# A change to a kernel

A Trainium2 kernel in raw Bass. Each change is traced through the code before it is run; then its result is given, and at the end why.

## The inputs

From the reference program:

~~~python
kernel_name = 'mk_seq_postln_d2_jaxref_r8_7caa44'
~~~

The reference program's inputs, by name, type and shape:

~~~text
L0_attn_x: float32 [4, 512, 128]
L0_attn_W_qkv: float32 [128, 384]
L0_attn_b_qkv: float32 [384]
L0_attn_W_out: float32 [128, 128]
L0_attn_b_out: float32 [128]
L0_ffn_w_gate: float32 [16, 128]
L0_ffn_w1_e: float32 [16, 64, 128]
L0_ffn_w3_e: float32 [16, 64, 128]
L0_ffn_w2_e: float32 [16, 128, 64]
L0_ffn_w1_s: float32 [128, 128]
L0_ffn_w3_s: float32 [128, 128]
L0_ffn_w2_s: float32 [128, 128]
L1_attn_Wq: float32 [128, 128]
L1_attn_bq: float32 [128]
L1_attn_Wk: float32 [128, 128]
L1_attn_bk: float32 [128]
L1_attn_Wv: float32 [128, 128]
L1_attn_bv: float32 [128]
L1_attn_Wo: float32 [128, 128]
L1_attn_bo: float32 [128]
L1_attn_random_matrix: float32 [8, 32]
L1_ffn_W: float32 [128, 128]
L1_ffn_b: float32 [128]
L1_ffn_R: float32 [8, 128]
L1_ffn_A: float32 [8, 16, 128]
L1_ffn_B: float32 [8, 128, 16]
~~~

## The kernel

This version passes the check below. Parts that the changes do not touch are left out, as marked.

~~~python
from collections import defaultdict
from contextlib import ExitStack
import numpy as np
import concourse.bass as bass
from concourse import mybir
P = 128
F32 = mybir.dt.float32
BF16 = mybir.dt.bfloat16
ALU = mybir.AluOpType
ACT = mybir.ActivationFunctionType
X = mybir.AxisListType.X
NB, T, D = 4, 512, 128
NT = T // P
H, DH = 16, 8
HG = 4
NG = H // HG
GROUPS = NB * NG
UNITS = GROUPS * HG * NT
LOOK = 24
KROW = 9 * DH
SROW = KROW + 3
E0, F0, EP = 16, 64, 8
PAIRS = EP + 1
E1, R1 = 8, 16
M1 = 32
HV = DH + 1
KVC = HG * HV
LN_EPS = 1e-5
TWO_ONES = float(np.array([0x3F803F80], np.uint32).view(np.float32)[0])
EARLY = dict(w_kq=4 * D, b_rope=4, cos=T, sin=T, w_v=D, ident=P, bv_row=D)
LATE = dict(w_out=D, bout_row=D, wg=E0, w1s=D, w3s=D, w2s=D, reset16=NT * E0, reset8=NT * E1, w1=E0 * F0, w3=E0 * F0,
            w2=EP * D, wq=D, wk=D, bqk=2, rbd=H * M1 // 2, wv1=D, bv1_row=D, mask=KVC, wo1=D, bo1_row=D,
            lr=E1, la=E1 * R1, lw=D, lb=D, lb_row=D)
LATE_PARTS = (("w_out", "reset8"), ("w1", "w1"), ("w3", "w3"), ("w2", "w2"), ("wq", "lb_row"))
def columns(widths):
    at, out = 0, {}
    for name, n in widths.items():
        out[name] = (at, at + n)
        at += n
    return out, at
EARLY_AT, EARLY_N = columns(EARLY)
LATE_AT, LATE_N = columns(LATE)
TEMPLATE = ((5, "heads", 0), (6, "heads", 1), (7, "heads", 2), (8, "heads", 3), (10, "attnT", 0), (12, "proj", 0),
            (15, "norm0", 0), (18, "resT", 0), (19, "gate", 0), (27, "combine", 0),
            (52, "chunk", 0), (54, "norm1", 0), (58, "x2T", 0), (59, "kT", 0), (60, "qT", 0), (61, "V", 0),
            (62, "K", 0), (63, "Kv", 0), (64, "K", 1), (65, "Kv", 1), (66, "Q", 0), (67, "Qv", 0), (67, "KV", 0),
            (68, "Q", 1), (69, "Qv", 1), (71, "O", 0), (72, "O", 1), (75, "AT", 0), (77, "Y1", 0), (80, "norm2", 0),
            (83, "x3T", 0), (92, "lg", 0), (104, "ghT", 0), (106, "Y2", 0), (109, "norm3", 0), (110, "save", 0))
def walk_of_work():
    at = defaultdict(list)
    for b in range(NB):
        own, base = HG * NT * NG * b, HG * NT * NG * (b + 1)
        if b == 1:
            for off, kind, i in ((-22, "rope", 0), (-21, "rope", 1), (-20, "rope", 2), (-19, "rope", 3), (-10, "split", 0),
                                 (-4, "split", 1), (-3, "store", 0), (3, "store", 1), (8, "val", 0)):
                at[off].append((kind, b, i))
        if b >= 2:
            for off, kind, i in ((11, "rope", 0), (12, "rope", 1), (13, "rope", 2), (14, "rope", 3), (15, "val", 0),
                                 (16, "split", 0), (19, "split", 1), (20, "store", 0), (24, "store", 1)):
                at[own - 64 + off].append((kind, b, i))
        if b:
            for g in range(NG):
                at[own - 64 + 27 + 16 * g].append(("stacks", b, g))
        at[own + 20].append(("bout", b, 0))
        for off, kind, i in TEMPLATE:
            at[base + off].append((kind, b, i))
        for k in range(PAIRS):
            g = base + (23 + 3 * k if k else 20)
            at[g].append(("G", b, k))
            at[g + 1].append(("U", b, k))
            if k:
                at[g + 2].append(("D", b, k - 1))
                at[g + 2].append(("C", b, k))
        at[base + 51].append(("D", b, EP))
    for i, t in enumerate((1, 3, 8, 11, 13)):
        at[t].append(("late", 0, i))
    order = []
    for t in range(-LOOK, max(at) + 1):
        if 0 <= t < UNITS:
            order.append(("S", t, 0))
        u = t + LOOK
        if u < UNITS:
            order.append(("M", u, 0))
            if u % 16 == 15:
                order.append(("mx", u // 16, 0))
        if u % 16 == 2 and 16 <= u < UNITS + 16:
            order.append(("max", u // 16 - 1, 0))
        if t % 4 == 2 and 6 <= t <= UNITS + 2:
            order.append(("PV", t // 4 - 1, 0))
        if t % 16 == 3 and 16 < t < UNITS + 16:
            order.append(("OU", t // 16 - 1, 0))
        order += sorted(at[t], key=lambda s: s[0] not in ("G", "U", "C", "D"))
        order.append(("step", t, 0))
    return order
def program(nc, x_in, xT_in, early_in, late_in, sel_in, identb_in, stack_dram, out):
    with ExitStack() as ctx:
        def sb(name, shape, dt=F32):
            return ctx.enter_context(nc.sbuf_tensor(name, shape, dt))
        def sem(name):
            return ctx.enter_context(nc.semaphore(name))
# ... lines 101 to 107 left out
        xT = sb("xT", [P, NB * T])
        res = sb("res", [P, NB * NT, D])
# ... lines 110 to 112 left out
        QS = sb("QS", [P, H, T], BF16)
        KS = sb("KS", [P, H, T], BF16)
        VA = sb("VA", [P, 2, NT, H, HV])
        probs = sb("probs", [P, 2, HG, T])
        OU = sb("OU", [P, NG, T])
# ... lines 118 to 123 left out
        attnT = sb("attnT", [P, 2, T])
        stats = sb("stats", [P, NT, 6])
        mv = sb("mv", [P, NB, NT, 2])
        var = sb("var", [P, NB, NT])
        rstd = sb("rstd", [P, NB, NT])
        minus_half = sb("minus_half", [P, NT])
        warm = sb("warm", [P, 1])
        rt = sb("rt", [P, 20, NT * E0])
        cT = sb("cT", [3 * E0, NB, T], BF16)
        cparts = sb("cparts", [P, NT, 3 * E0], BF16)
        gate_s = sb("gate_s", [P, 2, T])
        hid = sb("hid", [P, 3, T])
        kT = sb("kT", [P, T])
        qT = sb("qT", [P, T])
        eneg = sb("eneg", [P, 2, T])
        KF = sb("KF", [P, NT, H * M1])
        QF = sb("QF", [P, NG, T])
        VK = sb("VK", [P, NT, H, HV])
        KVB = sb("KVB", [P, NG, KVC])
# ... lines 143 to 146 left out
        ghT = sb("ghT", [P, T])
        psum = ctx.enter_context(nc.psum_tensor("psum", [P, 8, 512], F32))
        ps = [psum[:, i, :] for i in range(8)]
        PVB, YB = 4, 5
        rope_ld, table_ld, early_ld, x_ld, res_ld, identb_ld, sel_ld, init_pool, init_dve = (
            sem(n) for n in ("rope_ld", "table_ld", "early_ld", "x_ld", "res_ld", "identb_ld", "sel_ld", "init_pool",
                             "init_dve"))
# ... lines 154 to 165 left out
        resT_done, x2T_done, x3T_done, kT_done, qT_done = (
            sem(n) for n in ("resT_done", "x2T_done", "x3T_done", "kT_done", "qT_done"))
        sum_done = [sem(f"sum_done{k}") for k in range(4)]
        stat_done = [sem(f"stat_done{k}") for k in range(4)]
        res_done = [sem(f"res_done{k}") for k in range(4)]
        bias_done = [sem(f"bias_done{k}") for k in range(4)]
        expneg_done, cparts_done, cT_done = (sem(n) for n in ("expneg_done", "cparts_done", "cT_done"))
        tanh_done, gated_done, prod_done, hid_done, down_done = (
            sem(n) for n in ("tanh_done", "gated_done", "prod_done", "hid_done", "down_done"))
        dve_chain, pool_chain, act_chain = (sem(n) for n in ("dve_chain", "pool_chain", "act_chain"))
        exp1_done, feat_done, vk_done, kvb_done = (sem(n) for n in ("exp1_done", "feat_done", "vk_done", "kvb_done"))
        lh_done, lsub_done, lexp_done, gh_done, ghT_done, stored = (
            sem(n) for n in ("lh_done", "lsub_done", "lexp_done", "gh_done", "ghT_done", "stored"))
        order = walk_of_work()
        prologue = [("rope", 0, m) for m in range(4)] + [("val", 0, 0)]
        ONE_BANK = ("rope", "val", "max", "heads", "attnT", "proj", "resT", "gate", "combine", "G", "U", "C", "x2T", "kT",
                    "qT", "V", "KV", "O", "AT", "Y1", "x3T", "ghT", "Y2")
        TWO_BANKS = {"K": ("Ka", "Kb"), "Q": ("Qa", "Qb"), "lg": ("lg", "lh")}
        UNCOUNTED = ("S", "M", "OU", "y")
        uses = [[] for _ in range(8)]
        spare, given = [5, 6, 7], 0
        for kind, b, i in prologue + order:
# ... lines 188 to 220 left out
        def bank_of(u):
            return ps[turn[u][0]]
        def wait_free(eng, u):
            bank, n = turn[u]
            if n:
                eng.wait_ge(*read_out(uses[bank][n - 1]))
        def wait_full(eng, u):
            bank, n = turn[u]
            eng.wait_ge(ps_full[bank], n + 1 - sum(v[0] in UNCOUNTED for v in uses[bank][:n]))
        def fullness(u):
            return ps_full[turn[u][0]]
        ADDED = {"proj": 0, "chunk": 1, "Y1": 2, "Y2": 3}
        sums = [(ADDED[kind], b) for kind, b, i in order if kind in ADDED]
        def z_of(k, b):
            return z[:, sums.index((k, b)) % 3, :, :]
        LATE_NEEDS = {k: i for i, (a, e) in enumerate(LATE_PARTS) for k in LATE if LATE_AT[a][0] <= LATE_AT[k][0] <= LATE_AT[e][0]}
        def wait_late(eng, name):
            eng.wait_ge(late_ld[LATE_NEEDS[name]], 16)
        block = ctx.enter_context(nc.Block())
        @block.sync
        def _(sp):
# ... lines 242 to 247 left out
            def store_group(b, i, g):
                src = parts[32 * g:32 * (g + 1), i, :, :]
                for n in range(3):
                    if i == 0:
                        dst = stack_dram[b, 0, g, 24 * n:24 * (n + 1)].rearrange("(p d) j t -> p (d j) t", p=3)
                    else:
                        dst = stack_dram[b, 1, g].rearrange("(p n d) j t -> p n (d j) t", p=3, n=3)[:, n]
                    sp.dma_start(dst.rearrange("p c t -> c p t"), src).then_inc(stack_st[g], 16)
            def load_group(b, g):
                sp.wait_ge(stack_st[g], 96 * (b + 1))
                if b:
                    sp.wait_ge(s_full, 64 * (b - 1) + 16 * (g + 1))
                else:
                    sp.wait_ge(init_pool, 2)
                for i in range(2):
                    dst = (KS, QS)[i][0:KROW, HG * g:HG * (g + 1), :].rearrange("r h t -> r (h t)")
                    sp.dma_start(dst, stack_dram[b, i, g].rearrange("r j t -> r (j t)")).then_inc(qk_ld[g], 16)
            def load_max(G):
                sp.wait_ge(maxp_done, G + 1)
                if G >= NG:
                    sp.wait_ge(s_full, 16 * (G - NG + 1))
                g = G % NG
                for i in range(3):
                    dst = QS[KROW + i:KROW + i + 1, HG * g:HG * (g + 1), :]
                    sp.dma_start(dst.rearrange("i h (q t) -> i (h q) t", q=NT), maxp[16 * i:16 * (i + 1), G % 2, :])\
                        .then_inc(maxrow_ld[G % 2], 16)
            sp.wait_ge(split_done[0], 3)
            store_group(0, 0, 0)
            sp.wait_ge(split_done[1], 3)
            store_group(0, 1, 0)
            for g in range(NG):
                if g + 1 < NG:
                    store_group(0, 0, g + 1)
                    store_group(0, 1, g + 1)
                load_group(0, g)
            sp.dma_start(xT[:, 2 * T:], xT_in[:, 2 * T:]).then_inc(x_ld, 16)
            sp.dma_start(res[:, :, :], x_in.rearrange("(n p) d -> p n d", p=P)).then_inc(res_ld, 16)
            for kind, b, i in order:
                if kind == "max":
# ... lines 287 to 298 left out
                if kind == "save":
                    sp.wait_ge(res_done[3], b + 1)
                    sp.dma_start(out[b * T:(b + 1) * T, :].rearrange("(n p) d -> p n d", p=P),
                                 res[:, b * NT:(b + 1) * NT, :]).then_inc(stored, 16)
            sp.wait_ge(stored, 16 * NB)
        @block.gpsimd
        def _(pool):
            G_ = nc.gpsimd
            n = [0]
            def link(ins):
                n[0] += 1
                ins.then_inc(pool_chain, 1)
                pool.wait_ge(pool_chain, n[0])
            def tt(o, a, b, op):
                return G_.tensor_tensor(out=o, in0=a, in1=b, op=op)
            def rope_split(b, i):
                v = rot[:, 2 * i, :]
                pool.wait_ge(rot_done, 4 * (b - 1) + 2 * i + 2)
                link(tt(v, v, c_["cos"], ALU.mult))
                link(tt(rot[:, 2 * i + 1, :], rot[:, 2 * i + 1, :], c_["sin"], ALU.mult))
                link(tt(v, v, rot[:, 2 * i + 1, :], ALU.add))
                for g in range(NG):
                    pool.wait_ge(stack_st[g], 96 * b)
                G_.tensor_scalar(parts[:, i, 0, :], v, 1.0, None, ALU.mult).then_inc(split_done[i], 1)
            def rest_split(b, i):
                v = rot[:, 2 * i, :]
                pool.wait_ge(split_done[i], 3 * b + 1)
                link(tt(v, v, parts[:, i, 0, :], ALU.subtract))
                G_.tensor_scalar(parts[:, i, 1, :], v, 1.0, None, ALU.mult).then_inc(split_done[i], 1)
                pool.wait_ge(split_done[i], 3 * b + 2)
                tt(parts[:, i, 2, :], v, parts[:, i, 1, :], ALU.subtract).then_inc(split_done[i], 1)
            def split_max(G):
                o = mpart[:, G % 2, :]
                v = negmax[:, G % 4, :]
                pool.wait_ge(sm_free, 16 * (G + 1))
                if G >= 2:
                    wait_full(pool, ("max", G - 2, 0))
                link(G_.tensor_scalar(o[:, 0:16], v, 1.0, None, ALU.mult))
                link(tt(mrest[:, :], v, o[:, 0:16], ALU.subtract))
                link(G_.tensor_scalar(o[:, 16:32], mrest[:, :], 1.0, None, ALU.mult))
                tt(o[:, 32:48], mrest[:, :], o[:, 16:32], ALU.subtract).then_inc(mpart_done, 1)
            def normalise(k, b):
                pool.wait_ge(stat_done[k], b + 1)
                link(G_.tensor_scalar(var[:, b, :], mv[:, b, :, 1], LN_EPS, None, ALU.add))
                link(tt(rstd[:, b, :], var[:, b, :], minus_half[:, :], ALU.pow))
                for t in range(NT):
                    ins = G_.tensor_scalar(res[:, b * NT + t, :], z_of(k, b)[:, t, :], mv[:, b, t, 0:1],
                                           rstd[:, b, t:t + 1], ALU.subtract, ALU.mult)
                ins.then_inc(res_done[k], 1)
            def add_row(name, k, b):
                v = res[:, b * NT:(b + 1) * NT, :]
                tt(v, v, c_[name].unsqueeze(1).to_broadcast([P, NT, D]), ALU.add).then_inc(bias_done[k], 1)
            G_.memset(minus_half[:, :], -0.5).then_inc(init_pool, 1)
            pool.wait_ge(init_pool, 1)
            G_.memset(KS[64:96, :, :].rearrange("p h t -> p (h t)").bitcast(F32), TWO_ONES).then_inc(init_pool, 1)
            pool.wait_ge(init_pool, 2)
            G_.memset(VA[:, :, :, :, DH:HV], 1.0).then_inc(init_pool, 1)
            G_.memset(VK[:, :, :, DH:HV], 1.0).then_inc(init_pool, 1)
            pool.wait_ge(init_pool, 4)
            pool.wait_ge(table_ld, 16)
            for kind, b, i in order:
                if kind == "mx":
                    split_max(b)
                if kind == "rope" and i % 2 == 1:
# ... lines 363 to 367 left out
                    wait_late(pool, "bout_row")
                    add_row("bout_row", 0, b)
                if kind in ("norm0", "norm1", "norm2", "norm3"):
                    normalise(int(kind[4]), b)
                if kind == "x2T":
                    pool.wait_ge(x2T_done, b + 1)
                    wait_late(pool, "bo1_row")
# ... lines 375 to 379 left out
        def _(pe):
            mm = nc.tensor.matmul
            tr = nc.tensor.transpose
            def scores_for_max(u):
                G, i = divmod(u, HG * NT)
                b, g = divmod(G, NG)
                h, qt = HG * g + i // NT, i % NT
                if i == 0:
                    pe.wait_ge(qk_ld[g], 32 * (b + 1))
                if u >= 2:
                    pe.wait_ge(sm_free, u - 1)
                mm(ps[2 + u % 2][:, :], QS[0:KROW, h, qt * P:(qt + 1) * P], KS[0:KROW, h, :],
                   start=True, stop=True).then_inc(sm_full, 1)
            def scores(t):
                n, j = divmod(t, HG)
                G, kt = divmod(n, NT)
                h = HG * (G % NG) + j
                if t % 16 == 0:
                    pe.wait_ge(maxrow_ld[G % 2], 48 * (G // 2 + 1))
                if t >= 2:
                    pe.wait_ge(exp_done, t - 1)
                mm(ps[t % 2][:, :], KS[0:SROW, h, kt * P:(kt + 1) * P], QS[0:SROW, h, :],
                   start=True, stop=True).then_inc(s_full, 1)
# ... lines 403 to 418 left out
            def features(b, i):
                for half, u in enumerate((("Ka", b, i), ("Kb", b, i))):
                    wait_free(pe, u)
                rows = (slice(0, 64), slice(64, 128))
                for t in range(2):
                    for half, u in enumerate((("Ka", b, i), ("Kb", b, i))):
                        k = slice((2 * i + t) * P, (2 * i + t + 1) * P)
                        ins = mm(bank_of(u)[:, t * 256:(t + 1) * 256], kT[rows[half], k], c_["rbd"][rows[half], :],
                                 start=True, stop=True, tile_position=(64 * half, 0))
                        if t == 1:
                            ins.then_inc(fullness(u), 1)
            def query_features(b, i):
                for half, u in enumerate((("Qa", b, i), ("Qb", b, i))):
                    wait_free(pe, u)
                rows = (slice(0, 64), slice(64, 128))
                for half, u in enumerate((("Qa", b, i), ("Qb", b, i))):
                    mm(bank_of(u)[:, :], c_["rbd"][rows[half], i * P:(i + 1) * P], qT[rows[half], :],
                       start=True, stop=True, tile_position=(64 * half, 0)).then_inc(fullness(u), 1)
            def down(b, k):
                pe.wait_ge(hid_done, PAIRS * b + k + 1)
                u = ("y", b, 0)
                if k == 0:
                    wait_free(pe, u)
                w2 = c_["w2"][:, (k - 1) * D:k * D] if k else c_["w2s"]
                for t in range(NT):
                    last_ = mm(bank_of(u)[:, t * D:(t + 1) * D], hid[:, (PAIRS * b + k) % 3, t * P:(t + 1) * P], w2,
                               start=(k == 0 and t == 0), stop=(k == EP and t == NT - 1), skip_group_check=True)
                last_.then_inc(down_done, 1)
            def one_bank(kind, b, i):
# ... lines 448 to 450 left out
                def tile_of(t):
                    return xT[:, b * T + t * P:b * T + (t + 1) * P]
                def cols(t, n_=P):
                    return o[:, t * n_:(t + 1) * n_]
# ... lines 455 to 480 left out
                if kind in ("resT", "x2T", "x3T"):
                    pe.wait_ge(res_done[("resT", "x2T", "x3T").index(kind)], b + 1)
                    for t in range(NT):
                        last_ = tr(cols(t), res[:, b * NT + t, :], ident)
                if kind == "gate":
                    pe.wait_ge(resT_done, b + 1)
                    for t in range(NT):
                        last_ = mm(cols(t, E0), tile_of(t), c_["wg"], start=True, stop=True)
# ... lines 489 to 492 left out
                if kind in ("G", "U"):
                    name = {"G": "w1", "U": "w3"}[kind]
                    wait_late(pe, name)
                    wt = c_[name][:, (i - 1) * 2 * F0:i * 2 * F0] if i else c_[name + "s"]
                    last_ = mm(o[:, :], wt, x, start=True, stop=True)
                if kind == "C":
                    if i == 1:
# ... lines 500 to 543 left out
            def logits(b):
                pe.wait_ge(x3T_done, b + 1)
                for kind, name, n_ in (("lg", "lr", E1), ("lh", "la", P)):
                    u = (kind, b, 0)
                    wait_free(pe, u)
                    for t in range(NT):
                        last_ = mm(bank_of(u)[:, t * n_:(t + 1) * n_], xT[:, b * T + t * P:b * T + (t + 1) * P], c_[name],
                                   start=True, stop=True)
                    last_.then_inc(fullness(u), 1)
# ... lines 553 to 579 left out
        def _(act):
            fn = nc.scalar.activation
            n = [0]
            def exps(t):
                n_, j = divmod(t, HG)
                act.wait_ge(s_full, t + 1)
                if n_ >= 2:
                    act.wait_ge(pv_done, n_ - 1)
                fn(probs[:, n_ % 2, j, :], ps[t % 2][:, :], ACT.Exp, scale=float(DH) ** -0.5).then_inc(exp_done, 1)
            def outputs(G):
                b, g = divmod(G, NG)
                act.wait_ge(pv_done, NT * (G + 1))
                if b and g == 0:
                    wait_full(act, ("heads", b - 1, 3))
                fn(OU[:, g, :], ps[PVB][:, :], ACT.Copy).then_inc(o_evac, 1)
            def exp_below_zero(kind, b, i):
                pair = ((kind + "a", b, i), (kind + "b", b, i))
                first = 8 * b + 4 * (kind == "Q") + 2 * i
                for half, u in enumerate(pair):
                    wait_full(act, u)
                    if first + half >= 2:
                        act.wait_ge(feat_done, first + half - 1)
                    fn(eneg[:, half, :], bank_of(u)[:, :], ACT.Relu, scale=-1.0).then_inc(act_chain, 1)
                    n[0] += 1
                for half, u in enumerate(pair):
                    act.wait_ge(act_chain, n[0] - 1 + half)
                    fn(eneg[:, half, :], eneg[:, half, :], ACT.Exp, scale=-1.0).then_inc(exp1_done, 1)
            act.wait_ge(init_pool, 1)
            fn(warm[:, :], minus_half[:, 0:1], ACT.Exp)
            for kind, b, i in order:
                u = (kind, b, i)
                if kind == "S":
                    exps(b)
                if kind == "OU":
                    outputs(b)
                if kind == "rope":
                    wait_full(act, u)
                    if b >= 2:
                        act.wait_ge(split_done[i // 2], 3 * b)
                    fn(rot[:, i, :], bank_of(u)[:, :], ACT.Identity, bias=c_["b_rope"][:, i:i + 1]).then_inc(rot_done, 1)
                if kind == "max":
                    wait_full(act, u)
                    if b >= 2:
                        act.wait_ge(maxrow_ld[b % 2], 48 * (b // 2))
                    fn(maxp[:, b % 2, :], bank_of(u)[0:48, 0:P], ACT.Copy).then_inc(maxp_done, 1)
                if kind == "attnT":
                    wait_full(act, u)
                    if b:
                        wait_full(act, ("proj", b - 1, 0))
                    fn(attnT[:, 0, :], bank_of(u)[:, :], ACT.Copy).then_inc(attnT_done, 1)
                if kind == "AT":
                    wait_full(act, u)
                    if b:
                        wait_full(act, ("Y1", b - 1, 0))
                    fn(attnT[:, 1, :], bank_of(u)[:, :], ACT.Copy).then_inc(attnT1_done, 1)
                if kind in ("resT", "x2T", "x3T"):
                    wait_full(act, u)
                    if kind == "x2T":
                        act.wait_ge(down_done, (b + 1) * PAIRS)
                    fn(xT[:, b * T:(b + 1) * T], bank_of(u)[:, :], ACT.Copy)\
                        .then_inc({"resT": resT_done, "x2T": x2T_done, "x3T": x3T_done}[kind], 1)
                if kind == "gate":
                    wait_full(act, u)
                    if b:
                        act.wait_ge(cparts_done, b)
                    fn(rt[:, 0, :], bank_of(u)[:, 0:NT * E0], ACT.Exp, scale=-1.0).then_inc(expneg_done, 1)
                if kind == "combine":
                    wait_full(act, u)
                    fn(cT[:, b, :], bank_of(u)[0:3 * E0, :], ACT.Copy).then_inc(cT_done, 1)
                if kind == "G":
                    at = PAIRS * b + i
                    wait_full(act, u)
                    if at >= 2:
                        act.wait_ge(hid_done, at - 1)
                    fn(gate_s[:, at % 2, :], bank_of(u)[:, :], ACT.Tanh, scale=0.5).then_inc(tanh_done, 1)
                if kind in ("kT", "qT"):
                    wait_full(act, u)
                    tile, done, col, user = (kT, kT_done, 0, ("Kb", b - 1, 1)) if kind == "kT" else \
                        (qT, qT_done, 1, ("Qb", b - 1, 1))
                    if b:
                        wait_full(act, user)
                    fn(tile[:, :], bank_of(u)[:, :], ACT.Identity, bias=c_["bqk"][:, col:col + 1]).then_inc(done, 1)
                if kind in ("K", "Q"):
                    exp_below_zero(kind, b, i)
                if kind == "lg":
                    act.wait_ge(lsub_done, b + 1)
                    if b:
                        act.wait_ge(gh_done, b)
                    fn(rl[:, 1, :], rl[:, 0, :], ACT.Exp).then_inc(lexp_done, 1)
                    wait_full(act, ("lh", b, 0))
                    if b:
                        wait_full(act, ("ghT", b - 1, 0))
                    fn(gh[:, :, :].rearrange("p n d -> p (n d)"), bank_of(("lh", b, 0))[:, :], ACT.Copy).then_inc(lh_done, 1)
                if kind == "ghT":
                    wait_full(act, u)
                    if b:
                        wait_full(act, ("Y2", b - 1, 0))
                    fn(ghT[:, :], bank_of(u)[:, :], ACT.Copy).then_inc(ghT_done, 1)
        @block.vector
        def _(dve):
            V = nc.vector
            n = [0]
            def link(ins):
                n[0] += 1
                ins.then_inc(dve_chain, 1)
                dve.wait_ge(dve_chain, n[0])
            def after(ins):
                n[0] += 1
                at = n[0]
                ins.then_inc(dve_chain, 1)
                yield
                dve.wait_ge(dve_chain, at)
            urgent, routing = [], []
            def step(count):
                for _ in range(count):
                    while urgent or routing:
                        chain = urgent or routing
                        if next(chain[0], "end") != "end":
                            break
                        chain.pop(0)
            def finish(everything=False):
                while urgent or everything and routing:
                    step(1)
            def tt(o, a, b, op):
                return V.tensor_tensor(out=o, in0=a, in1=b, op=op)
            def r3(k, e, tile=rt):
                return tile[:, k, 0:NT * e].rearrange("p (t e) -> p t e", e=e)
            def add_residual(k, b, y):
                dve.wait_ge(*((res_done[0] if k == 1 else bias_done[k]), b + 1))
                at = sums.index((k, b))
                if at >= 3:
                    k_, b_ = sums[at - 3]
                    dve.wait_ge(res_done[k_], b_ + 1)
                tt(z_of(k, b), y.rearrange("p (t d) -> p t d", d=D), res[:, b * NT:(b + 1) * NT, :], ALU.add)\
                    .then_inc(sum_done[k], 1)
            stats_used = []
            def statistics(k, b):
                dve.wait_ge(sum_done[k], b + 1)
                if stats_used:
                    dve.wait_ge(*stats_used[-1])
                stats_used.append((stat_done[k], b + 1))
                if k:
                    dve.wait_ge(res_done[k - 1], b + 1)
                for t in range(NT):
                    ins = V.bn_stats(stats[:, t, :], z_of(k, b)[:, t, :])
                    if t < NT - 1:
                        yield
                yield from after(ins)
                for t in range(NT):
                    ins = V.bn_aggr(mv[:, b, t, :], stats[:, t, :])
                ins.then_inc(stat_done[k], 1)
                yield
            def top(tile, vals, m8, k, e, at, reset):
                thr = m8[:, :, k - 1:k].to_broadcast([P, NT, e])
                gt, eq, inc, le = (r3(at + i, e, tile) for i in range(4))
                cnt = tile[:, at + 4, 0:NT]
                tt(eq, vals, thr, ALU.is_equal)
                yield from after(tt(gt, vals, thr, ALU.is_gt))
                V.tensor_tensor_scan(tile[:, at + 2, 0:NT * e], c_[reset], tile[:, at + 1, 0:NT * e], 0.0, ALU.mult, ALU.add)
                yield from after(V.reduce_sum(cnt, gt, X))
                yield from after(V.tensor_scalar(cnt, cnt, -1.0, float(k), ALU.mult, ALU.add))
                yield from after(tt(le, inc, cnt.unsqueeze(2).to_broadcast([P, NT, e]), ALU.is_le))
                yield from after(tt(eq, eq, le, ALU.mult))
                yield from after(tt(gt, gt, eq, ALU.add))
            def route(a):
                dve.wait_ge(expneg_done, a + 1)
                s = r3(1, E0)
                yield from after(V.tensor_scalar(rt[:, 0, :], rt[:, 0, :], 1.0, None, ALU.add))
                yield from after(V.reciprocal(rt[:, 1, :], rt[:, 0, :]))
                sg = rt[:, 1, :].rearrange("p (g e) -> p g e", e=4)
                pr = rt[:, 2:4, :].rearrange("p a n -> p (a n)")[:, 0:96].rearrange("p (g e) -> p g e", e=6)
                tt(pr[:, :, 0:3], sg[:, :, 0:3], sg[:, :, 1:4], ALU.add)
                tt(pr[:, :, 3:5], sg[:, :, 0:2], sg[:, :, 2:4], ALU.add)
                gs = r3(4, 8)
                V.memset(gs[:, :, 4:8], -1.0)
                yield from after(tt(pr[:, :, 5:6], sg[:, :, 0:1], sg[:, :, 3:4], ALU.add))
                yield from after(V.tensor_reduce(out=gs[:, :, 0:4], in_=pr.rearrange("p (t g) e -> p t g e", g=4), axis=X,
                                                 op=ALU.max))
                m8 = r3(5, 8)
                for t in range(NT):
                    ins = V.max(m8[:, t, :], gs[:, t, :])
                yield from after(ins)
                yield from top(rt, gs, m8, 2, 8, 6, "reset8")
                allow = r3(6, 8)[:, :, 0:4]
                am1 = r3(11, 4)
                V.tensor_scalar(am1, allow, -1.0, None, ALU.add)
                mk = rt[:, 12, :].rearrange("p (t g e) -> p t g e", g=4, e=4)
                s44 = rt[:, 1, :].rearrange("p (t g e) -> p t g e", g=4, e=4)
                yield from after(tt(mk, s44, allow.unsqueeze(3).to_broadcast([P, NT, 4, 4]), ALU.mult))
                yield from after(tt(mk, mk, am1.unsqueeze(3).to_broadcast([P, NT, 4, 4]), ALU.add))
                masked = r3(12, E0)
                for t in range(NT):
                    ins = V.max(m8[:, t, :], masked[:, t, :])
                yield from after(ins)
                yield from top(rt, masked, m8, 4, E0, 13, "reset16")
                w = r3(18, E0)
                yield from after(tt(w, s, r3(13, E0), ALU.mult))
                tot = rt[:, 19, 0:NT]
                yield from after(V.reduce_sum(tot, w, X))
                yield from after(V.tensor_scalar(tot, tot, 1e-6, None, ALU.add))
                yield from after(V.reciprocal(tot, tot))
                yield from after(tt(w, w, tot.unsqueeze(2).to_broadcast([P, NT, E0]), ALU.mult))
                if a:
                    wait_full(dve, ("combine", a - 1, 0))
                yield from after(V.tensor_copy(cparts[:, :, 0:E0], w))
                yield from after(tt(w, w, cparts[:, :, 0:E0], ALU.subtract))
                yield from after(V.tensor_copy(cparts[:, :, E0:2 * E0], w))
                tt(cparts[:, :, 2 * E0:], w, cparts[:, :, E0:2 * E0], ALU.subtract).then_inc(cparts_done, 1)
                yield
# ... lines 789 to 809 left out
            def reduce_scores(u):
                G, i = divmod(u, HG * NT)
                dve.wait_ge(sm_full, u + 1)
                if i == 0 and G >= 4:
                    dve.wait_ge(mpart_done, G - 3)
                V.tensor_reduce(out=negmax[:, G % 4, i:i + 1], in_=ps[2 + u % 2][:, :], axis=X, op=ALU.max,
                                negate=True).then_inc(sm_free, 1)
            def first_rope(u):
                m = u[2]
                wait_full(dve, u)
                if m == 0:
                    dve.wait_ge(table_ld, 16)
                V.scalar_tensor_tensor(out=rot[:, m, :], in0=bank_of(u)[:, :], scalar=c_["b_rope"][:, m:m + 1],
                                       in1=c_["cos"] if m % 2 == 0 else c_["sin"],
                                       op0=ALU.add, op1=ALU.mult).then_inc(rot0_done, 1)
                if m % 2:
                    dve.wait_ge(rot0_done, m + 1)
                    i = m // 2
                    v = rot[:, m - 1, :]
                    link(tt(v, v, rot[:, m, :], ALU.add))
                    V.tensor_copy(parts[:, i, 0, :], v).then_inc(split_done[i], 1)
                    dve.wait_ge(split_done[i], 1)
                    link(tt(v, v, parts[:, i, 0, :], ALU.subtract))
                    V.tensor_copy(parts[:, i, 1, :], v).then_inc(split_done[i], 1)
                    dve.wait_ge(split_done[i], 2)
                    tt(parts[:, i, 2, :], v, parts[:, i, 1, :], ALU.subtract).then_inc(split_done[i], 1)
            def new_values(b):
                u = ("val", b, 0)
                wait_full(dve, u)
                if b >= 2:
                    dve.wait_ge(pv_done, NG * NT * (b - 1))
                tt(VA[:, b % 2, :, :, 0:DH], bank_of(u)[:, :].rearrange("p (t h d) -> p t h d", t=NT, d=DH),
                   c_["bv_row"].rearrange("p (h d) -> p h d", d=DH).unsqueeze(1).to_broadcast([P, NT, H, DH]),
                   ALU.add).then_inc(v_done, 1)
            def gated(b, k):
                at = PAIRS * b + k
                h_ = gate_s[:, at % 2, :]
                dve.wait_ge(tanh_done, at + 1)
                V.scalar_tensor_tensor(out=h_, in0=h_, scalar=1.0, in1=bank_of(("G", b, k))[:, :],
                                       op0=ALU.add, op1=ALU.mult).then_inc(gated_done, 1)
                step(1)
                wait_full(dve, ("U", b, k))
                dve.wait_ge(gated_done, at + 1)
                if k:
                    tt(h_, h_, bank_of(("U", b, k))[:, :], ALU.mult).then_inc(prod_done, 1)
                else:
                    if at >= 3:
                        dve.wait_ge(down_done, at - 2)
                    V.scalar_tensor_tensor(out=hid[:, at % 3, :], in0=h_, scalar=0.5, in1=bank_of(("U", b, k))[:, :],
                                           op0=ALU.mult, op1=ALU.mult).then_inc(hid_done, 1)
            def weighed(b, k):
                at = PAIRS * b + k
                dve.wait_ge(prod_done, EP * b + k)
                wait_full(dve, ("C", b, k))
                if at >= 3:
                    dve.wait_ge(down_done, at - 2)
                tt(hid[:, at % 3, :], gate_s[:, at % 2, :], bank_of(("C", b, k))[:, :], ALU.mult).then_inc(hid_done, 1)
            def above_zero(kind, b, i):
                first = 8 * b + 4 * (kind == "Q") + 2 * i
                for half in range(2):
                    u = (kind + "ab"[half], b, i)
                    dve.wait_ge(exp1_done, first + half + 1)
                    if b and i == 0 and half == 0:
                        wait_full(dve, ("KV", b - 1, 0) if kind == "K" else ("O", b - 1, 1))
                    if kind == "K":
                        o = KF[:, 2 * i:2 * i + 2, half * 256:(half + 1) * 256]
                        e, v = (a.rearrange("p (t f) -> p t f", t=2) for a in (eneg[:, half, :], bank_of(u)))
                    else:
                        o, e, v = QF[:, 2 * half + i, :], eneg[:, half, :], bank_of(u)[:, :]
                    V.scalar_tensor_tensor(out=o, in0=v, scalar=0.0, in1=e, op0=ALU.max, op1=ALU.add)\
                        .then_inc(feat_done, 1)
                    step(1)
            V.memset(ps[PVB][:, :], 0.0).then_inc(init_dve, 1)
            for s in prologue:
                if s[0] == "rope":
                    first_rope(s)
                else:
                    dve.wait_ge(early_ld, 16)
                    new_values(0)
            for kind, b, i in order:
                u = (kind, b, i)
                if kind == "M":
                    reduce_scores(b)
                if kind == "step":
                    step(6 if routing else 3)
                if kind == "val":
                    new_values(b)
                if kind == "heads":
                    wait_full(dve, u)
                    if b and i == 0:
                        wait_full(dve, ("attnT", b - 1, 0))
                    v = bank_of(u)[:, :].rearrange("p (h c) -> p h c", c=32)
                    link(V.reciprocal(rden[:, i, :], v[:, :, DH]))
                    tt(attn[:, 0, i, :].rearrange("p (h d) -> p h d", d=DH), v[:, :, 0:DH],
                       rden[:, i, :].unsqueeze(2).to_broadcast([P, H, DH]), ALU.mult).then_inc(attn_done, 1)
                if kind in ("proj", "Y1", "Y2"):
                    wait_full(dve, u)
# ... lines 907 to 909 left out
                    dve.wait_ge(down_done, (b + 1) * PAIRS)
                    add_residual(1, b, ps[YB][:, :])
                    urgent.append(statistics(1, b))
                if kind in ("norm0", "norm1", "norm2", "norm3", "combine", "ghT"):
                    finish(kind in ("combine", "ghT"))
                if kind == "gate":
                    wait_late(dve, "reset16")
                    routing.append(route(b))
# ... lines 918 to 921 left out
                if kind == "V":
                    wait_full(dve, u)
                    if b:
                        wait_full(dve, ("KV", b - 1, 0))
                    wait_late(dve, "bv1_row")
                    tt(VK[:, :, :, 0:DH], bank_of(u)[:, :].rearrange("p (t h d) -> p t h d", t=NT, d=DH),
# ... lines 928 to 954 left out
def rows(v):
    return np.broadcast_to(np.asarray(v)[None, :], (P, v.shape[0]))
def kernel(**inputs):
# ... lines 958 to 965 left out
    order, partner = head * DH + d, head * DH + (d + DH // 2) % DH
# ... lines 967 to 983 left out
    def reset(e):
        v = np.ones((P, NT, e), np.float32)
        v[:, :, 0] = 0.0
        return v.reshape(P, NT * e)
# ... lines 988 to 1007 left out
    args = [nc.dram_tensor(k, v.shape, mybir.dt.from_np(v.dtype), kind="ExternalInput").ap() for k, v in arrays.items()]
    stack_dram = nc.dram_tensor("stack_dram", (NB, 2, NG, KROW, HG, T), BF16, kind="Internal").ap()
    out = nc.dram_tensor("out_y", (NB * T, D), F32, kind="ExternalOutput").ap()
# ... lines 1011 to 1014 left out
~~~

## The check

Each version is built for the chip and then run in the instruction-level simulator with its race detector on. The run must end, and the outputs must be finite and agree with the reference within bounds. A version can fail by a data race, a semaphore race, a deadlock, NaN or inf, wrong values, a read of memory that it has not written, or a refusal by the build. The simulator fills memory that was never written with NaN and refuses most reads of bytes that still belong to an earlier tile.

## Change 1, to the kernel above

~~~diff
--- before.py
+++ after.py
@@ -40,38 +40,37 @@
     return out, at
 EARLY_AT, EARLY_N = columns(EARLY)
 LATE_AT, LATE_N = columns(LATE)
-TEMPLATE = ((5, "heads", 0), (6, "heads", 1), (7, "heads", 2), (8, "heads", 3), (10, "attnT", 0), (12, "proj", 0),
-            (15, "norm0", 0), (18, "resT", 0), (19, "gate", 0), (27, "combine", 0),
-            (52, "chunk", 0), (54, "norm1", 0), (58, "x2T", 0), (59, "kT", 0), (60, "qT", 0), (61, "V", 0),
-            (62, "K", 0), (63, "Kv", 0), (64, "K", 1), (65, "Kv", 1), (66, "Q", 0), (67, "Qv", 0), (67, "KV", 0),
-            (68, "Q", 1), (69, "Qv", 1), (71, "O", 0), (72, "O", 1), (75, "AT", 0), (77, "Y1", 0), (80, "norm2", 0),
-            (83, "x3T", 0), (92, "lg", 0), (104, "ghT", 0), (106, "Y2", 0), (109, "norm3", 0), (110, "save", 0))
+GATES = 5
+TEMPLATE = ((5, "heads", 0), (7, "heads", 1), (10, "heads", 2), (11, "heads", 3), (13, "attnT", 0), (14, "proj", 0),
+            (17, "norm0", 0), (20, "resT", 0), (21, "gate", 0), (33, "combine", 0),
+            (58, "chunk", 0), (60, "norm1", 0), (62, "x2T", 0), (63, "kT", 0), (64, "qT", 0), (65, "V", 0),
+            (66, "K", 0), (67, "Kv", 0), (68, "K", 1), (69, "Kv", 1), (70, "Q", 0), (71, "Qv", 0), (72, "KV", 0),
+            (73, "Q", 1), (74, "Qv", 1), (76, "O", 0), (78, "O", 1), (80, "AT", 0), (82, "Y1", 0), (85, "norm2", 0),
+            (88, "x3T", 0), (95, "lg", 0), (110, "ghT", 0), (112, "Y2", 0), (115, "norm3", 0), (118, "save", 0))
 def walk_of_work():
     at = defaultdict(list)
     for b in range(NB):
         own, base = HG * NT * NG * b, HG * NT * NG * (b + 1)
+        if b >= 2:
+            for off, kind, i in ((25, "rope", 0), (26, "rope", 1), (27, "rope", 2), (28, "rope", 3), (34, "split", 0),
+                                 (38, "store", 0), (41, "split", 1), (46, "store", 1)):
+                at[own - 128 + off].append((kind, b, i))
+            at[own - 64 + 15].append(("val", b, 0))
         if b == 1:
-            for off, kind, i in ((-22, "rope", 0), (-21, "rope", 1), (-20, "rope", 2), (-19, "rope", 3), (-10, "split", 0),
-                                 (-4, "split", 1), (-3, "store", 0), (3, "store", 1), (8, "val", 0)):
+            for off, kind, i in ((-18, "split", 0), (-14, "split", 1), (-13, "store", 0), (-3, "store", 1), (8, "val", 0)):
                 at[off].append((kind, b, i))
-        if b >= 2:
-            for off, kind, i in ((11, "rope", 0), (12, "rope", 1), (13, "rope", 2), (14, "rope", 3), (15, "val", 0),
-                                 (16, "split", 0), (19, "split", 1), (20, "store", 0), (24, "store", 1)):
-                at[own - 64 + off].append((kind, b, i))
         if b:
             for g in range(NG):
-                at[own - 64 + 27 + 16 * g].append(("stacks", b, g))
+                at[own - 64 + 17 + 16 * g].append(("stacks", b, g))
         at[own + 20].append(("bout", b, 0))
         for off, kind, i in TEMPLATE:
             at[base + off].append((kind, b, i))
         for k in range(PAIRS):
-            g = base + (23 + 3 * k if k else 20)
-            at[g].append(("G", b, k))
-            at[g + 1].append(("U", b, k))
+            at[base + 21 + 3 * k].append(("G", b, k))
+            at[base + 22 + 3 * k].append(("U", b, k))
             if k:
-                at[g + 2].append(("D", b, k - 1))
-                at[g + 2].append(("C", b, k))
-        at[base + 51].append(("D", b, EP))
+                at[base + 32 + 3 * k].append(("C", b, k))
+            at[base + (33 + 3 * k if k else 24)].append(("D", b, k))
     for i, t in enumerate((1, 3, 8, 11, 13)):
         at[t].append(("late", 0, i))
     order = []
@@ -131,7 +130,7 @@
         rt = sb("rt", [P, 20, NT * E0])
         cT = sb("cT", [3 * E0, NB, T], BF16)
         cparts = sb("cparts", [P, NT, 3 * E0], BF16)
-        gate_s = sb("gate_s", [P, 2, T])
+        gate_s = sb("gate_s", [P, GATES, T])
         hid = sb("hid", [P, 3, T])
         kT = sb("kT", [P, T])
         qT = sb("qT", [P, T])
@@ -167,6 +166,7 @@
             sem(n) for n in ("resT_done", "x2T_done", "x3T_done", "kT_done", "qT_done"))
         sum_done = [sem(f"sum_done{k}") for k in range(4)]
         stat_done = [sem(f"stat_done{k}") for k in range(4)]
+        rstd_done = [sem(f"rstd_done{k}") for k in range(4)]
         res_done = [sem(f"res_done{k}") for k in range(4)]
         bias_done = [sem(f"bias_done{k}") for k in range(4)]
         expneg_done, cparts_done, cT_done = (sem(n) for n in ("expneg_done", "cparts_done", "cT_done"))
@@ -177,7 +177,7 @@
         lh_done, lsub_done, lexp_done, gh_done, ghT_done, stored = (
             sem(n) for n in ("lh_done", "lsub_done", "lexp_done", "gh_done", "ghT_done", "stored"))
         order = walk_of_work()
-        prologue = [("rope", 0, m) for m in range(4)] + [("val", 0, 0)]
+        prologue = [("rope", 0, m) for m in range(4)] + [("val", 0, 0)] + [("rope", 1, m) for m in range(4)]
         ONE_BANK = ("rope", "val", "max", "heads", "attnT", "proj", "resT", "gate", "combine", "G", "U", "C", "x2T", "kT",
                     "qT", "V", "KV", "O", "AT", "Y1", "x3T", "ghT", "Y2")
         TWO_BANKS = {"K": ("Ka", "Kb"), "Q": ("Qa", "Qb"), "lg": ("lg", "lh")}
@@ -275,10 +275,10 @@
             store_group(0, 0, 0)
             sp.wait_ge(split_done[1], 3)
             store_group(0, 1, 0)
-            for g in range(NG):
-                if g + 1 < NG:
-                    store_group(0, 0, g + 1)
-                    store_group(0, 1, g + 1)
+            load_group(0, 0)
+            for g in range(1, NG):
+                store_group(0, 0, g)
+                store_group(0, 1, g)
                 load_group(0, g)
             sp.dma_start(xT[:, 2 * T:], xT_in[:, 2 * T:]).then_inc(x_ld, 16)
             sp.dma_start(res[:, :, :], x_in.rearrange("(n p) d -> p n d", p=P)).then_inc(res_ld, 16)
@@ -337,14 +337,10 @@
                 link(tt(mrest[:, :], v, o[:, 0:16], ALU.subtract))
                 link(G_.tensor_scalar(o[:, 16:32], mrest[:, :], 1.0, None, ALU.mult))
                 tt(o[:, 32:48], mrest[:, :], o[:, 16:32], ALU.subtract).then_inc(mpart_done, 1)
-            def normalise(k, b):
+            def deviation(k, b):
                 pool.wait_ge(stat_done[k], b + 1)
                 link(G_.tensor_scalar(var[:, b, :], mv[:, b, :, 1], LN_EPS, None, ALU.add))
-                link(tt(rstd[:, b, :], var[:, b, :], minus_half[:, :], ALU.pow))
-                for t in range(NT):
-                    ins = G_.tensor_scalar(res[:, b * NT + t, :], z_of(k, b)[:, t, :], mv[:, b, t, 0:1],
-                                           rstd[:, b, t:t + 1], ALU.subtract, ALU.mult)
-                ins.then_inc(res_done[k], 1)
+                tt(rstd[:, b, :], var[:, b, :], minus_half[:, :], ALU.pow).then_inc(rstd_done[k], 1)
             def add_row(name, k, b):
                 v = res[:, b * NT:(b + 1) * NT, :]
                 tt(v, v, c_[name].unsqueeze(1).to_broadcast([P, NT, D]), ALU.add).then_inc(bias_done[k], 1)
@@ -356,7 +352,7 @@
             G_.memset(VK[:, :, :, DH:HV], 1.0).then_inc(init_pool, 1)
             pool.wait_ge(init_pool, 4)
             pool.wait_ge(table_ld, 16)
-            for kind, b, i in order:
+            for kind, b, i in prologue[5:] + order:
                 if kind == "mx":
                     split_max(b)
                 if kind == "rope" and i % 2 == 1:
@@ -368,7 +364,7 @@
                     wait_late(pool, "bout_row")
                     add_row("bout_row", 0, b)
                 if kind in ("norm0", "norm1", "norm2", "norm3"):
-                    normalise(int(kind[4]), b)
+                    deviation(int(kind[4]), b)
                 if kind == "x2T":
                     pool.wait_ge(x2T_done, b + 1)
                     wait_late(pool, "bo1_row")
@@ -493,6 +489,8 @@
                 if kind in ("G", "U"):
                     name = {"G": "w1", "U": "w3"}[kind]
                     wait_late(pe, name)
+                    if kind == "G" and i == 0:
+                        pe.wait_ge(resT_done, b + 1)
                     wt = c_[name][:, (i - 1) * 2 * F0:i * 2 * F0] if i else c_[name + "s"]
                     last_ = mm(o[:, :], wt, x, start=True, stop=True)
                 if kind == "C":
@@ -606,7 +604,7 @@
                     fn(eneg[:, half, :], eneg[:, half, :], ACT.Exp, scale=-1.0).then_inc(exp1_done, 1)
             act.wait_ge(init_pool, 1)
             fn(warm[:, :], minus_half[:, 0:1], ACT.Exp)
-            for kind, b, i in order:
+            for kind, b, i in prologue[5:] + order:
                 u = (kind, b, i)
                 if kind == "S":
                     exps(b)
@@ -649,9 +647,9 @@
                 if kind == "G":
                     at = PAIRS * b + i
                     wait_full(act, u)
-                    if at >= 2:
-                        act.wait_ge(hid_done, at - 1)
-                    fn(gate_s[:, at % 2, :], bank_of(u)[:, :], ACT.Tanh, scale=0.5).then_inc(tanh_done, 1)
+                    if at >= GATES:
+                        act.wait_ge(hid_done, at - GATES + 1)
+                    fn(gate_s[:, at % GATES, :], bank_of(u)[:, :], ACT.Tanh, scale=0.5).then_inc(tanh_done, 1)
                 if kind in ("kT", "qT"):
                     wait_full(act, u)
                     tile, done, col, user = (kT, kT_done, 0, ("Kb", b - 1, 1)) if kind == "kT" else \
@@ -690,16 +688,20 @@
                 yield
                 dve.wait_ge(dve_chain, at)
             urgent, routing = [], []
-            def step(count):
+            def step(count, chains=None):
                 for _ in range(count):
-                    while urgent or routing:
-                        chain = urgent or routing
+                    while chains if chains is not None else urgent or routing:
+                        chain = chains if chains is not None else urgent or routing
                         if next(chain[0], "end") != "end":
                             break
                         chain.pop(0)
             def finish(everything=False):
                 while urgent or everything and routing:
                     step(1)
+            def spread(t):
+                step(2, urgent)
+                if routing:
+                    step(3, routing)
             def tt(o, a, b, op):
                 return V.tensor_tensor(out=o, in0=a, in1=b, op=op)
             def r3(k, e, tile=rt):
@@ -729,6 +731,14 @@
                     ins = V.bn_aggr(mv[:, b, t, :], stats[:, t, :])
                 ins.then_inc(stat_done[k], 1)
                 yield
+            def normalise(k, b):
+                dve.wait_ge(rstd_done[k], b + 1)
+                for t in range(NT):
+                    ins = V.tensor_scalar(res[:, b * NT + t, :], z_of(k, b)[:, t, :], mv[:, b, t, 0:1],
+                                          rstd[:, b, t:t + 1], ALU.subtract, ALU.mult)
+                    if t == NT - 1:
+                        ins.then_inc(res_done[k], 1)
+                    yield
             def top(tile, vals, m8, k, e, at, reset):
                 thr = m8[:, :, k - 1:k].to_broadcast([P, NT, e])
                 gt, eq, inc, le = (r3(at + i, e, tile) for i in range(4))
@@ -843,11 +853,11 @@
                    ALU.add).then_inc(v_done, 1)
             def gated(b, k):
                 at = PAIRS * b + k
-                h_ = gate_s[:, at % 2, :]
+                h_ = gate_s[:, at % GATES, :]
                 dve.wait_ge(tanh_done, at + 1)
                 V.scalar_tensor_tensor(out=h_, in0=h_, scalar=1.0, in1=bank_of(("G", b, k))[:, :],
                                        op0=ALU.add, op1=ALU.mult).then_inc(gated_done, 1)
-                step(1)
+                step(1, urgent)
                 wait_full(dve, ("U", b, k))
                 dve.wait_ge(gated_done, at + 1)
                 if k:
@@ -863,7 +873,7 @@
                 wait_full(dve, ("C", b, k))
                 if at >= 3:
                     dve.wait_ge(down_done, at - 2)
-                tt(hid[:, at % 3, :], gate_s[:, at % 2, :], bank_of(("C", b, k))[:, :], ALU.mult).then_inc(hid_done, 1)
+                tt(hid[:, at % 3, :], gate_s[:, at % GATES, :], bank_of(("C", b, k))[:, :], ALU.mult).then_inc(hid_done, 1)
             def above_zero(kind, b, i):
                 first = 8 * b + 4 * (kind == "Q") + 2 * i
                 for half in range(2):
@@ -878,20 +888,18 @@
                         o, e, v = QF[:, 2 * half + i, :], eneg[:, half, :], bank_of(u)[:, :]
                     V.scalar_tensor_tensor(out=o, in0=v, scalar=0.0, in1=e, op0=ALU.max, op1=ALU.add)\
                         .then_inc(feat_done, 1)
-                    step(1)
+                    step(1, urgent)
             V.memset(ps[PVB][:, :], 0.0).then_inc(init_dve, 1)
-            for s in prologue:
-                if s[0] == "rope":
-                    first_rope(s)
-                else:
-                    dve.wait_ge(early_ld, 16)
-                    new_values(0)
+            for s in prologue[:4]:
+                first_rope(s)
+            dve.wait_ge(early_ld, 16)
+            new_values(0)
             for kind, b, i in order:
                 u = (kind, b, i)
                 if kind == "M":
                     reduce_scores(b)
                 if kind == "step":
-                    step(6 if routing else 3)
+                    spread(b)
                 if kind == "val":
                     new_values(b)
                 if kind == "heads":
@@ -910,8 +918,13 @@
                     dve.wait_ge(down_done, (b + 1) * PAIRS)
                     add_residual(1, b, ps[YB][:, :])
                     urgent.append(statistics(1, b))
-                if kind in ("norm0", "norm1", "norm2", "norm3", "combine", "ghT"):
-                    finish(kind in ("combine", "ghT"))
+                if kind in ("norm0", "norm1", "norm2", "norm3", "resT", "x2T", "x3T", "save"):
+                    finish()
+                if kind[:4] == "norm":
+                    urgent.append(normalise(int(kind[4]), b))
+                if kind in ("combine", "ghT"):
+                    while routing:
+                        step(1, routing)
                 if kind == "gate":
                     wait_late(dve, "reset16")
                     routing.append(route(b))
~~~

### Trace

1. Hunks in order.
- TEMPLATE moves; GATES = 5. Ropes of b≥2 move 50 units earlier, ropes of b=1 leave the walk, and stacks move from 27 to 17. G/U go to 21/22+3k, C to 32+3k, D to 33+3k, D0 to 24.
- gate_s grows from 2 to 5 slots.
- Semaphores rstd_done[0..3] are added.
- The prologue gains ("rope",1,0..3).
- SP: load_group(0,0) comes before the stores of group 1.
- Pool: normalise becomes deviation; its loop starts with prologue[5:].
- PE: G0 waits on resT_done.
- ACT: its loop starts with prologue[5:]; Tanh uses `at % GATES`.
- DVE: step takes a list; spread and a normalise generator are new; gated and weighed use GATES; only prologue[:4] uses first_rope; finish is called at more kinds.

2. gate_s. Tanh for at ≥ 5 waits `hid_done >= at - GATES + 1`. For at=5 that is 1, given by U0 at unit 22, while G5 is at 36. For at=6 it is 2, given by weighed k=1 at C1, unit 35; G6 is at 39. For at=9 (b=1, k=0) it is 5, C4 of b=0. hid_done follows at order, because weighed runs k=1..8 after k=0. The last reader of a slot is the instruction that raises hid_done, so five slots are covered. Is weighed early for its product? `dve.wait_ge(prod_done, EP * b + k)` closes it.

3. hid, 3 slots. weighed waits `down_done >= at - 2`, so at=3 needs D0 (unit 24) and at=8 needs D5 (48) before C8 (56). D8 at 57 precedes chunk at 58. D0 needs hid_done 1 from U0 at 22. No cycle.

4. G0 now sorts ahead of gate in unit 21, so gate's wait on resT_done would come too late. The added `pe.wait_ge(resT_done, b + 1)` covers it. The ACT write of xT at x2T still waits on down_done (b+1)*9.

5. Rope of b=1 on ACT: `if b >= 2: act.wait_ge(split_done...)` gives b=1 no wait. Can ACT overwrite rot while DVE still splits batch 0? The bank assignment is left out in part; the printed `spare, given = [5, 6, 7], 0` suggests a rotation. Under it: rope(0,0..3) → 5,6,7,5, val → 6, rope(1,0..3) → 7,5,6,7. rope(1,0) needs bank 7 read by rope(0,2), the third rot0_done, issued after DVE's last read of rot[:,0]. rope(1,1) needs the fourth rot0_done; rot[:,1] was consumed before a link. rope(1,2) needs val's readout, issued after both splits. rope(1,3) comes later on PE. The Trainium skill states that VectorE is strict FIFO, and these increments are attached to later DVE instructions of that queue. Each overwrite has an ordered path, on the assumed rotation.

6. Does ACT see b_rope? DVE waits on table_ld before the first rot0_done, and the same bank path carries that to ACT.

7. Pool's rope_split(1,i) waits on `stack_st[g] >= 96` for all g. Each group gets 6 stores of 16, so 96. SP's stores and batch-0 loads need only split_done from DVE and init_pool 2, which Pool raises before its loop. No cycle. Pool's fourth split_done increment comes after stack_st, hence after SP's waits for 3, so no mixed increments meet that wait.

8. Ropes of b=2 are at units 25 to 28. ACT waits split_done 6, from splits at -18 and -14. Pool waits stack_st 192, from stores at -13 and -3. For b=3: ropes at 89 to 92, splits of b=2 at 34 and 41, stores at 38 and 46. All are earlier in the walk.

9. Stacks at own-64+17+16g wait `s_full >= 64(b-1)+16(g+1)`; the last such S is at own-64+16g+15, two units earlier. M for that group starts at own-64+16g+40. Row maxima touch other rows of QS. SP is not held past a unit that feeds it.

10. normalise on DVE. stat_done from bn_aggr → Pool's deviation → rstd_done → DVE wait, so mv and rstd are both ordered before the read. The next bn_aggr on mv[:,b] follows the wait on res_done[k-1], and Pool's next rstd write follows that stat_done. The last of four instructions raises res_done. tensor_scalar with two fp32 [P,1] scalars is legal on VectorE.

11. Could DVE wait on its own unissued normalise? finish() at resT 20, x2T 62, x3T 88, save 118 issues it. The additions run: proj0 (base+14), chunk0 58, proj1 78, Y1 82, Y2 112, chunk1 122. Each waits three back: Y1 on proj0, Y2 on chunk0 (issued by 62), chunk1 on proj1 (issued by 84), proj2 at 142 on Y1 (by 88). All are issued. At 82 the list holds normalise(0,b+1) then statistics(2,b), which is FIFO, so its wait on the previous stat_done is met.

12. res: add_row on Pool follows x2T_done, thus the PE reads and the DVE write. normalise(2) follows bias_done[2] through the sum. Overwrites by normalise(1) follow down_done, after resT's transposes.

13. step with an empty list: `while chains` is false for [], so it returns. finish() may advance routing once urgent empties; that is harmless.

14. Routing overlap. gate of b+1 is at base+85, lg of b at 95, combine of b+1 at 97. ACT stalls at lg for lsub_done, which DVE raises inline at lg; lora_gates is behind route in one FIFO list. route has 29 yields; spreads at 85 to 94 give 30, so route is gone before lg. At 97 combine drains the rest, with lexp and lh from ACT at 95. PE at 96 and 97 needs exps only up to S95, issued before lg. G4 at 97 sorts ahead of combine; gated's caller is in the lines left out. Its need for U full suggests kind U (98), after the drain. Open only in that respect.

15. Two-bank uses: K 66/Kv 67, Q0 70/Qv 71, Q1 73/Qv 74. lg/lh at 95 follow G3/U3, both read by 95. Apart from max at 74, which PE's wait_free covers, readers precede later claimants.

16. Space: gate_s adds 6144 bytes. The printed tiles and constants sum to about 168,000; z, rot, parts, attn, gh and rl bring that near 196,000 of about 212,800. It appears to fit, although the full total cannot be formed.

17. Weighing. No fault is found on the printed lines. The riskiest new access is ACT's write of rot for b=1 in the prologue, closed by wait_full behind wait_free on rot0_done and val. The residual risks are the hidden bank assignment and the place where gated is called. The forecast is a pass.

Verdict before the run: it passes the check (chance of passing: 77 in 100).

### Result

The version passed the check. It also gave the right result on a Trainium2 chip.

## Why change 1 passed

A near version failed with a data race:

~~~text
RaceCondition: Single-core race (core 0)
WRITE(xT) without proper synchronization with prior op READ(xT) which is PE instruction #335, but this WRITE is only synchronized with PE instructions through #332.
Prior Instruction I-1291 :  PE Matmult wait:S[late_ld1]>=16 out=[dt.float32@psum_set+3072:[[4096, 128], [1, 512]]] in=[dt.float32@xT_set:[[2048, 128], [1, 512]], dt.float32@late_set+272:[[5406, 128], [1, 128]]] start_tensor_calc=True stop_tensor_calc=True tile_size=(128, 128) tile_position=(0, 0)  update:S[ps_full6]++1
[cut]
~~~

From that version to this one:

~~~diff
--- before.py
+++ after.py
@@ -47,5 +47,5 @@
             (66, "K", 0), (67, "Kv", 0), (68, "K", 1), (69, "Kv", 1), (70, "Q", 0), (71, "Qv", 0), (72, "KV", 0),
             (73, "Q", 1), (74, "Qv", 1), (76, "O", 0), (78, "O", 1), (80, "AT", 0), (82, "Y1", 0), (85, "norm2", 0),
-            (88, "x3T", 0), (94, "lg", 0), (110, "ghT", 0), (112, "Y2", 0), (115, "norm3", 0), (118, "save", 0))
+            (88, "x3T", 0), (95, "lg", 0), (110, "ghT", 0), (112, "Y2", 0), (115, "norm3", 0), (118, "save", 0))
 def walk_of_work():
     at = defaultdict(list)
@@ -56,5 +56,5 @@
                                  (38, "store", 0), (41, "split", 1), (46, "store", 1)):
                 at[own - 128 + off].append((kind, b, i))
-            at[own - 64 + 9].append(("val", b, 0))
+            at[own - 64 + 15].append(("val", b, 0))
         if b == 1:
             for off, kind, i in ((-18, "split", 0), (-14, "split", 1), (-13, "store", 0), (-3, "store", 1), (8, "val", 0)):
@@ -490,4 +490,6 @@
                     name = {"G": "w1", "U": "w3"}[kind]
                     wait_late(pe, name)
+                    if kind == "G" and i == 0:
+                        pe.wait_ge(resT_done, b + 1)
                     wt = c_[name][:, (i - 1) * 2 * F0:i * 2 * F0] if i else c_[name + "s"]
                     last_ = mm(o[:, :], wt, x, start=True, stop=True)
~~~

The fragile place is unit 21. `order += sorted(at[t], key=lambda s: s[0] not in ("G", "U", "C", "D"))` puts `G` 0 in front of `gate`, though both sit at 21. Only `gate` had `pe.wait_ge(resT_done, b + 1)`. In the starting kernel `gate` at 19 preceded `G` 0 at 20 on the same PE queue, so its wait covered the matmul.

The near version had no such wait on `G` 0. Its message names a PE matmul that reads 512 columns of `xT` from column 0, with weights at `late_set+272`. `w_out`, `bout_row` and `wg` take 128 + 128 + 16 = 272 columns, so those weights are `w1s`, and the instruction is `G` 0 of batch 0. The unnamed writer is likely ScalarE's `resT` copy `fn(xT[:, b * T:(b + 1) * T], ...)`. It was ordered only behind PE #332, while the read is #335.

The added `if kind == "G" and i == 0: pe.wait_ge(resT_done, b + 1)` makes the matmul wait for that copy. The rule comes from the code and the message: the read must follow the producer's completion increment. The Trainium skill's architecture page agrees that engines synchronise only through semaphores. The given result includes a correct run on a chip; no chip run of the near version is shown.

The trace in hindsight. The forecast was right. Step 4 decided it: `G` 0 sorts ahead of `gate`, and the added wait on `resT_done` covers its read of `xT`. Recounted: 29 yields in `route`, 30 routing steps over units 85 to 94, 6144 added bytes in `gate_s`, and 6 × 16 = 96 per group on `stack_st`. Step 5 rested on a guessed bank rotation, step 14 left the caller of `gated` open, and step 16 formed only a partial space total. The passing build and runs settle the fit and show no fault from the hidden assignment or caller, though not which rotation is used.

To carry over. When a schedule change puts two work items in one unit, apply the sort within the unit and check that the item now issued first on its engine carries the wait it used to inherit from the other.
